# A change to a kernel

A Trainium2 kernel in raw Bass. Each change is traced through the code before it is run; then its result is given, and at the end why.

## The inputs

From the reference program:

~~~python
kernel_name = 'mk_decoder_preln_d4_seqx_r8_a1d446'
~~~

The reference program's inputs, by name, type and shape:

~~~text
x: float32 [8, 256, 128]
ctx_1024: float32 [8, 256, 128]
mask_BxS_ik0: int32 [8, 256]
mask_Bx1xSxS2_ff0: float32 [8, 1, 256, 256]
L0_attn_wq: float32 [128, 128]
L0_attn_wk: float32 [128, 128]
L0_attn_wv: float32 [128, 128]
L0_attn_wo: float32 [128, 128]
L0_attn_norm1_w: float32 [128]
L0_attn_norm2_w: float32 [128]
L0_attn_w1: float32 [512, 128]
L0_attn_w2: float32 [128, 512]
L0_attn_w3: float32 [512, 128]
L0_xattn_Wq: float32 [128, 128]
L0_xattn_bq: float32 [128]
L0_xattn_Wk: float32 [128, 128]
L0_xattn_bk: float32 [128]
L0_xattn_Wv: float32 [128, 128]
L0_xattn_bv: float32 [128]
L0_xattn_Wo: float32 [128, 128]
L0_xattn_bo: float32 [128]
L0_ffn_router_w: float32 [8, 128]
L0_ffn_router_b: float32 [8]
L0_ffn_temperature: float32 [1]
L0_ffn_wg: float32 [8, 128, 256]
L0_ffn_wp: float32 [8, 128, 256]
L0_ffn_wo: float32 [8, 256, 128]
L1_attn_qkv_w: float32 [384, 128]
L1_attn_qkv_b: float32 [384]
L1_attn_proj_w: float32 [128, 128]
L1_attn_proj_b: float32 [128]
L1_xattn_wq: float32 [128, 128]
L1_xattn_wk: float32 [128, 128]
L1_xattn_wv: float32 [128, 128]
L1_xattn_wo: float32 [128, 128]
L1_xattn_bq: float32 [128]
L1_xattn_bk: float32 [128]
L1_xattn_bv: float32 [128]
L1_xattn_bo: float32 [128]
L1_ffn_w_gate: float32 [512, 128]
L1_ffn_w_up: float32 [512, 128]
L1_ffn_w_down: float32 [128, 512]
L2_attn_Wqkv: float32 [384, 128]
L2_attn_bqkv: float32 [384]
L2_attn_gq: float32 [128]
L2_attn_gk: float32 [128]
L2_attn_Wout: float32 [128, 128]
L2_attn_bout: float32 [128]
L2_attn_gout: float32 [128]
L2_xattn_Wq: float32 [128, 1024]
L2_xattn_bq: float32 [1024]
L2_xattn_Wk: float32 [128, 1024]
L2_xattn_bk: float32 [1024]
L2_xattn_Wv: float32 [128, 1024]
L2_xattn_bv: float32 [1024]
L2_xattn_Wo: float32 [1024, 128]
L2_xattn_bo: float32 [128]
L2_ffn_gate_w: float32 [128, 8]
L2_ffn_gate_b: float32 [8]
L2_ffn_w1: float32 [8, 128, 256]
L2_ffn_b1: float32 [8, 256]
L2_ffn_w2: float32 [8, 128, 256]
L2_ffn_b2: float32 [8, 256]
L2_ffn_wg: float32 [8, 256, 256]
L2_ffn_bg: float32 [8, 256]
L2_ffn_w3: float32 [8, 256, 128]
L2_ffn_b3: float32 [8, 128]
L3_attn_qkv_w: float32 [384, 128]
L3_attn_proj_w: float32 [128, 128]
L3_attn_proj_b: float32 [128]
L3_xattn_Wq: float32 [128, 128]
L3_xattn_bq: float32 [128]
L3_xattn_Wk: float32 [128, 128]
L3_xattn_bk: float32 [128]
L3_xattn_Wv: float32 [128, 128]
L3_xattn_bv: float32 [128]
L3_xattn_Wo: float32 [128, 128]
L3_xattn_bo: float32 [128]
L3_ffn_w1: float32 [512, 128]
L3_ffn_b1: float32 [512]
L3_ffn_w2: float32 [128, 512]
L3_ffn_b2: float32 [128]
~~~

## The kernel

This version passes the check below. Parts that the changes do not touch are left out, as marked.

~~~python
# ... lines 1 to 4 stand in the diff
from concourse import mybir
P = 128
SEQS, SEQ, D = 8, 256, 128
TILES = SEQS * SEQ // P
PT = 4
PAIR = PT * P
PAIRS = TILES // PT
HEADS, HD = 16, 8
GROUPS = 4
Q_PARTS, K_PARTS = (0, 0, 1, 1, 0, 2), (0, 1, 0, 1, 2, 0)
AUG = 8 * len(Q_PARTS)
# ... lines 16 to 24 left out
SUBLAYERS = ["L0_attn", "L0_xattn", "L0_ffn", "L1_attn", "L1_xattn", "L1_ffn",
             "L2_attn", "L2_xattn", "L2_ffn", "L3_attn", "L3_xattn", "L3_ffn"]
class Link:
    def __init__(self, eng, sem):
        self.eng, self.sem, self.n = eng, sem, 0
    def tick(self, ins):
        self.n += 1
        ins.then_inc(self.sem, 1)
        return self.n
    def upto(self, n):
        self.eng.wait_ge(self.sem, n)
    def settle(self):
        self.eng.wait_ge(self.sem, self.n)
# ... lines 38 to 40 left out
class Core:
# ... lines 42 to 55 left out
        self.ps = ctx.enter_context(nc.psum_tensor("ps", [P, 8, 512], F32))
        self.lay = sb("lay", [P, 2, 3, HEADS // 2, P], BF16)
        self.keys = sb("keys", [P, 2, HEADS // 2, PAIR], BF16)
# ... lines 59 to 72 left out
        self.ident = self.c("ident")
    def c(self, name):
        o, n = self.layout["const"][name]
        return self.const[:, o:o + n]
# ... lines 77 to 92 left out
    def weights(self, k):
        region, lay = self.region(k), self.layout[SUBLAYERS[k]]
# ... lines 95 to 107 left out
def bcast(ap, axis, shape):
    return ap.unsqueeze(axis).to_broadcast(shape)
def load_weights(C, eng, k, packed):
    w = C.layout[SUBLAYERS[k]]["_width"]
    h = w // 2
    for a, b in ((0, h), (h, w)):
        eng.dma_start(C.region(k)[:, a:b], packed[SUBLAYERS[k]][:, a:b]).then_inc(C.weights_loaded[k], 16)
def start_sublayer(C, k, ks, packed, setup=None):
# ... lines 116 to 137 left out
def norm_steps(v, L, C, a, b, rows=None, mean_square=False, done=None):
# ... lines 139 to 167 left out
    C.normed_ahead = True
# ... lines 169 to 178 left out
    moments(v, L, C, [C.xt(i, t) for t in range(PT)])
# ... lines 180 to 225 left out
def split_rows(g, L, parts, middle, rest, row):
# ... lines 227 to 230 left out
    L(g.tensor_copy(parts[32:64], middle[32:64]))
    return L.tick(g.tensor_copy(parts[64:96], rest[64:96]))
# ... lines 233 to 236 left out
def turn_tiles(pe, C, bank, src, ready, done):
    for t in range(PT):
        pe.wait_ge(ready, t + 1)
        ins = pe.transpose(C.ps[:, bank, t * P:(t + 1) * P], src[:, t, :], C.ident)
# ... lines 241 to 253 left out
def attend8(C, k, ks, packed, *, cross, rope=False, causal=False, boundary=None, inner=None):
    nc, w, ps, S = C.nc, C.weights(k), C.ps, C.sem
    kk, V, maxs = C.keys, C.values, C.maxs
    GP, WINDOW = HEADS // 2, HEADS
    SLOTS = PAIRS * WINDOW
# ... lines 259 to 267 stand in the diff
    KINDS = 2 if rope else 1
    normed = C.take_normed()
    after = (lambda m: min(m, 2) + 1) if rope else (lambda m: (not normed) + (m == PAIRS - 1))
    with ExitStack() as ctx:
        sb = lambda name, shape, dt=F32: ctx.enter_context(nc.sbuf_tensor(f"{SUBLAYERS[k]}_{name}", shape, dt))
# ... lines 273 to 281 left out
        qs = sb("qs", [P, 2, GP, PAIR], BF16)
# ... lines 283 to 291 left out
        if masked:
            shape = [P, P] if causal else [P, 2, 2, 2 * SEQ]
            maskT, turnedT = (sb(n, shape, BF16) for n in ("maskT", "turnedT"))
            maskQ = sb("maskQ", [P, SEQ] if causal else shape)
# ... lines 296 to 305 left out
        half = [slice(64 * j, 64 * j + 64) for j in range(2)]
        kvT = lambda m, a=0, b=PAIR: C.ctxT[:, m * PAIR + a:m * PAIR + b] if cross else hT[:, a:b]
        xp = lambda m: C.x[:, m * PAIR:(m + 1) * PAIR]
        slot = lambda s: (s // WINDOW, s % WINDOW // GP, s % GP)
# ... lines 310 to 320 stand in the diff
        def masks_made(eng, m, name):
            if causal:
                eng.wait_ge(S("mask_ready"), 1 if name == "maskT" else 3)
            elif m:
                eng.wait_ge(S("mask_ready"), 8 * m)
            else:
                eng.wait_ge(S(f"first_{name}"), 4)
        def turn_masks(sp, m):
            masks_made(sp, m, "maskT")
            part = lambda one: one[:, :] if causal else one[:, m % 2, :, :]
            sp.dma_start(part(turnedT)[half[0]], part(maskT)[half[1]]).then_inc(S("turned_maskT"), 16)
            sp.dma_start(part(turnedT)[half[1]], part(maskT)[half[0]]).then_inc(S("turned_maskT"), 16)
        def lay_keys(eng, m):
            eng.wait_ge(S("k_parts"), m + 1)
            if m >= 2:
                eng.wait_ge(S("p_ready"), WINDOW * (m - 1))
# ... lines 337 to 353 stand in the diff
                at = ks.index(k)
                if boundary is not None:
                    sp.dma_start(bnd[:, 0, :], rowwise[0:1, 0:PAIR].to_broadcast([P, PAIR]))\
                      .then_inc(S("first_boundary"), 16)
# ... lines 358 to 367 stand in the diff
                          .then_inc(S("boundary_loaded"), 16)
# ... lines 369 to 380 stand in the diff
                def beside_maximum(p):
                    if 0 < p.tau <= SLOTS:
# ... lines 383 to 386 left out
                def first(m, n):
                    parts_free(g, m, n)
                    L(g.tensor_copy(parts(m, n, 0), full[:, n, :]))
                def remainder(m, n):
                    if not rope:
                        g.wait_ge(S(("q_full", "k_full")[n]), m + 1)
                    L(g.tensor_tensor(rest[:, n, :], full[:, n, :], parts(m, n, 0), ALU.subtract))
                def second(m, n):
                    if not rope:
                        parts_free(g, m, n)
                    L(g.tensor_copy(parts(m, n, 1), rest[:, n, :]))
                def third(m, n):
                    g.tensor_tensor(parts(m, n, 2), rest[:, n, :], parts(m, n, 1), ALU.subtract)\
# ... lines 400 to 472 left out
            def _(v):
# ... lines 474 to 517 left out
                        yield v.tensor_tensor_scan(idx[:, cols], bndf[:, cols], C.c("zeros"), 0.0, ALU.add, ALU.add)\
# ... lines 519 to 528 left out
                def values(m):
                    bv = w("bv").rearrange("p (h d) -> p h d", d=HD)
                    v.wait_ge(S("v_proj"), m + 1)
                    v.tensor_tensor(V[:, m % 2 * PT:(m % 2 + 1) * PT, :, 0:HD],
                                    ps[:, BANK_B if m else FIRST_V, :].rearrange("p (t h d) -> p t h d", t=PT, d=HD),
                                    bcast(bv, 1, [P, PT, HEADS, HD]), ALU.add).then_inc(S("v_ready"), 1)
# ... lines 535 to 539 left out
                def maximum(s):
# ... lines 541 to 544 left out
                    if masked:
                        m, b, gp = slot(s)
                        for qt in range(2):
                            n = (qt + 1) * P if causal else SEQ
                            one = maskQ[:, SEQ - n:SEQ] if causal else maskQ[:, m % 2, b, qt * SEQ:(qt + 1) * SEQ]
# ... lines 550 to 558 left out
                def add_max(s):
                    m, b, gp = slot(s)
# ... lines 561 to 563 left out
                    v.tensor_tensor(qm[:, s % 2, :], qs[:, m % 2, gp, b * SEQ:(b + 1) * SEQ], C.psb(BANK_T)[:, 0:SEQ],
                                    ALU.add).then_inc(S("max_in_q"), 1)
                def turned(n, col):
                    return ps[:, BANK_T, SEQ:2 * SEQ].rearrange("p (t j e) -> p t j e", t=2, e=32)[:, :, :, col]
                def invert(g):
                    v.wait_ge(S("pv_turned"), g + 1)
                    return L.tick(v.reciprocal(sums[:, g % 2, :, :], turned(g, HD)))
                def normalise(g, inverted):
                    m, b, h0 = g // (2 * GROUPS), g // GROUPS % 2, (g % GROUPS) * 4 * HD
# ... lines 573 to 575 left out
                    dst = att[:, t0:t0 + 2, h0:h0 + 4 * HD].rearrange("p t (j d) -> p t j d", d=HD)
                    L.upto(inverted)
                    v.tensor_tensor(dst, turned(g, slice(0, HD)), bcast(sums[:, g % 2, :, :], 3, [P, 2, 4, HD]),
# ... lines 579 to 585 left out
                def split_query():
                    if rope:
                        L(v.tensor_tensor(full[:, 0, :], rotc[:, 0, 0, :], rotc[:, 0, 1, :], ALU.add))
                        L(v.tensor_copy(parts(0, 0, 0), full[:, 0, :]))
                    else:
                        v.wait_ge(S("q_full"), 1)
                    L(v.tensor_tensor(rest[:, 0, :], full[:, 0, :], parts(0, 0, 0), ALU.subtract))
# ... lines 593 to 602 stand in the diff
                    drain(norms(0, AHEAD))
                if boundary is not None:
                    for _ in ranks(0):
# ... lines 606 to 626 left out
                for p in places:
# ... lines 628 to 630 left out
                        if m is not None:
                            side = ranks(m)
                    if s == (4 if boundary is not None else 0):
# ... lines 634 to 647 stand in the diff
                    if rope:
                        for n, a, t, angles in ((1, 0, 1, "cosK"), (1, 1, 2, "sinK"),
                                                (0, 0, 3, "cosK"), (0, 1, 4, "sinK")):
# ... lines 651 to 663 left out
                    if 0 <= s < SLOTS:
                        v.wait_ge(S("m_used"), s + 1)
                        v.tensor_tensor(rows_of(s)[:, :, :, AUG], whole(s), rows_of(s)[:, :, :, AUG + 1],
# ... lines 667 to 674 left out
                    if m is not None:
# ... lines 676 to 678 left out
                        if inner is not None:
                            v.tensor_tensor(inner[:, m * PAIR:(m + 1) * PAIR],
                                            xn[:, m * PT:(m + 1) * PT, :].rearrange("p t d -> p (t d)"),
                                            ps[:, BANK_B, :], ALU.add).then_inc(S("added"), 1)
                        else:
                            v.wait_ge(S("bo_added"), m + 1)
                            v.tensor_tensor(xp(m), xp(m), ps[:, BANK_B, :], ALU.add).then_inc(S("added"), 1)
# ... lines 686 to 689 left out
            def _(a):
# ... lines 691 to 693 left out
                def exps(s):
# ... lines 695 to 697 left out
                    if causal:
                        a.activation(probs[:, s % RING, :, 0, :], ps[:, BANK_P:BANK_P + 2, 0:SEQ], ACT.Exp,
                                     scale=HD ** -0.5)
                        a.activation(probs[:, s % RING, :, 1, P:SEQ], ps[:, BANK_P:BANK_P + 2, SEQ + P:2 * SEQ],
                                     ACT.Exp, scale=HD ** -0.5).then_inc(S("probs_ready"), 1)
# ... lines 703 to 712 left out
                def turned_in(m):
                    a.wait_ge(S("xnT_ps"), m + 1)
                    if rope:
                        if m == 1:
                            a.wait_ge(S("v_proj"), 1)
                        a.activation(hT[:, :], ps[:, BANK_A, :], ACT.Copy, scale=w("norm1")).then_inc(S("hT_ready"), 1)
                    else:
                        a.activation(hT[:, :], ps[:, BANK_A, :], ACT.Copy).then_inc(S("hT_ready"), 1)
# ... lines 721 to 725 left out
                def whole(m, n):
# ... lines 727 to 729 left out
                    a.activation(full[:, n, :], ps[:, BANK_A if m or not n else BANK_B, :], ACT.Identity,
                                 bias=w(("bq", "bk")[n]))
                def first(m, n):
                    parts_free(a, m, n)
                    a.activation(parts(m, n, 0), ps[:, BANK_A if m or not n else BANK_B, :], ACT.Identity,
# ... lines 735 to 747 left out
                else:
                    for t in range(PT):
                        centre(0, t, 0, xn[:, t, :], "xn_ready")
                    whole(0, 1)
                    first(0, 1)
# ... lines 753 to 765 stand in the diff
                    if rope:
                        m = p.early(None, 13)
                        if m is not None:
# ... lines 769 to 772 left out
                    if not odd and 0 <= g < SLOTS // 2:
# ... lines 774 to 776 left out
                        a.activation(pv[:, g % 2, :], ps[:, BANK_V, 0:SEQ], ACT.Copy).then_inc(S("pv_copied"), 1)
# ... lines 778 to 810 left out
                    if m is not None:
                        a.wait_ge(S("attT_ps"), m + 1)
                        a.activation(attT[:, :], ps[:, BANK_B, :], ACT.Copy).then_inc(S("attT_ready"), 1)
            @block.tensor
            def _(pe):
# ... lines 816 to 824 left out
                def write_mask(bank, m, b, mask, turned):
                    for out, own in ((0, True), (1, False), (1, True), (0, False)):
                        j = out if own else 1 - out
                        one = (mask if own else turned)[half[j]]
                        dst = ps[half[out], bank + j, :]
                        if causal:
                            dst = dst.rearrange("p (c n) -> p c n", n=P)[:, 0:4:3, :]
                            one = bcast(one, 1, [64, 2, P])
                        else:
                            one = one[:, m % 2, b, :]
                        pe.matmul(dst, C.identb[half[j], half[j]], one, start=True, stop=False, skip_group_check=True)
# ... lines 836 to 842 stand in the diff
                        if rope:
# ... lines 844 to 851 stand in the diff
                        pe.wait_ge(S("m_used"), s)
                    for qt in range(2):
                        q0, c = b * SEQ + qt * P, qt * SEQ
                        n = (qt + 1) * P if causal else SEQ
                        for j in range(2):
                            mm = pe.matmul(ps[:, BANK_M + j, c:c + n], qs[half[j], m % 2, gp, q0:q0 + P],
                                           kk[half[j], m % 2, gp, b * SEQ:b * SEQ + n], start=True, stop=True)
                    mm.then_inc(S("m_ready"), 1)
                def turn_max(s):
                    pe.wait_ge(S("maxs_ready"), s + 1)
                    for qt in range(2):
                        mm = pe.transpose(C.psb(BANK_T)[:, qt * P:(qt + 1) * P], maxs[:, s % 2, qt, :], C.identb[:, :])
                    mm.then_inc(S("maxT_ready"), 1)
                def prob_scores(s):
                    m, b, gp = slot(s)
# ... lines 867 to 872 left out
                    if masked:
                        write_mask(BANK_P, m, b, maskT, turnedT)
                    for kt in range(2):
                        k0, c = b * SEQ + kt * P, kt * SEQ
                        for c0, c1 in ([(0, SEQ)] if not causal else [(0, P), (P, SEQ)][kt:]):
                            for j in range(2):
                                mm = pe.matmul(ps[:, BANK_P + j, c + c0:c + c1], kk[half[j], m % 2, gp, k0:k0 + P],
# ... lines 880 to 882 left out
                def weigh_values(g, kt):
# ... lines 884 to 891 left out
                    for j in range(4):
                        mm = pe.matmul(ps[32 * j:32 * j + 32, BANK_V, q0:SEQ],
# ... lines 894 to 899 left out
                def turn_values(s, g):
# ... lines 901 to 905 left out
                    for t in range(2):
                        mm = pe.transpose(ps[:, BANK_T, SEQ + t * P:SEQ + (t + 1) * P], pv[:, g % 2, t * P:(t + 1) * P],
                                          C.ident)
                    mm.then_inc(S("pv_turned"), 1)
                def place_key(gp):
                    bank = KEY_BANKS[gp]
                    if gp == 0:
# ... lines 913 to 920 stand in the diff
                    mm.then_inc(S("keys_placed"), 1)
                def place_query(gp):
                    bank = QUERY_BANKS[gp]
                    if gp == 0:
                        pe.wait_ge(S("q_parts"), 1)
                        pe.wait_ge(S("hT_ready"), 2) if rope else pe.wait_ge(S("q_full"), 1)
                    elif bank in KEY_BANKS:
                        key_copied(pe, KEY_BANKS.index(bank))
                    elif rope:
# ... lines 930 to 937 stand in the diff
                    mm.then_inc(S("queries_placed"), 1)
                def project(m, bank, wt, src, done):
                    pe.matmul(ps[:, bank, :], w(wt), src, start=True, stop=True).then_inc(S(done), 1)
# ... lines 941 to 947 left out
                def turn_normed(m):
                    for t in range(PT):
                        pe.wait_ge(S("xn_ready"), PT * m + t + 1)
                        mm = pe.transpose(ps[:, BANK_A, t * P:(t + 1) * P], hn[:, t, :], C.ident)
                    mm.then_inc(S("xnT_ps"), 1)
                def beside(p):
# ... lines 954 to 960 stand in the diff
                            pe.wait_ge(S("added"), m - 2)
                        project_values(m, BANK_B, range(0, 2))
                        yield
                        yield project_values(m, BANK_B, range(2, PT))
# ... lines 965 to 972 left out
                    if rope:
                        for n, wt in enumerate(ROPE_WEIGHTS):
                            m = p.early(n, 13 + n)
                            if m is not None:
                                if n:
                                    pe.wait_ge(S("rotated"), 4 * m + n)
                                else:
                                    pe.wait_ge(S("hT_ready"), m + 1)
                                    if m == 1:
                                        pe.wait_ge(S("q_ready"), 1)
                                yield project(m, BANK_A, wt, hT[:, :], "qk_proj")
                    else:
                        m = p.early(4, 16)
                        if m is not None:
                            pe.wait_ge(S("hT_ready"), m + 1)
                            yield project(m, BANK_A, "wq", hT[:, :], "q_proj")
                        m = p.early(0, 8)
                        if m is not None:
                            pe.wait_ge(S("q_full"), m)
                            if m == 1:
                                pe.wait_ge(S("q_ready"), 1)
                            yield project(m, BANK_A, "wk", kvT(m), "k_proj")
                    m = p.job(8, -1)
                    if m is not None:
# ... lines 997 to 999 left out
                        for t in range(PT):
                            mm = pe.transpose(ps[:, BANK_B, t * P:(t + 1) * P], att[:, m % 2 * PT + t, :], C.ident)
                        yield mm.then_inc(S("attT_ps"), 1)
                    m = p.job(10, -1)
                    if m is not None:
                        pe.wait_ge(S("attT_ready"), m + 1)
                        for t in range(PT):
                            mm = pe.matmul(ps[:, BANK_B, t * P:(t + 1) * P], attT[:, t * P:(t + 1) * P], w("wo"),
                                           start=True, stop=True)
                        yield mm.then_inc(S("out_ready"), 1)
                if rope:
                    turn_normed(0)
                    pe.wait_ge(S("hT_ready"), 1)
                    for n, wt in enumerate(ROPE_WEIGHTS):
                        project(0, ROPE_BANKS[n], wt, hT[:, :], "qk_proj")
# ... lines 1015 to 1017 left out
                else:
                    project(0, BANK_B, "wk", kvT(0), "k_proj")
                    project_values(0, FIRST_V, range(PT))
                    turn_normed(0)
                    if boundary is not None:
# ... lines 1023 to 1029 stand in the diff
                    side = beside(p)
                    g, odd = divmod(s - 6, 2)
                    if not odd and 0 <= g < SLOTS // 2:
                        turn_values(s, g)
                    if 0 <= s - 1 < SLOTS:
                        if s == 1:
                            pe.wait_ge(S("q_ready"), 2)
                        turn_max(s - 1)
# ... lines 1038 to 1057 stand in the diff
    nc, w, ps = C.nc, C.weights(k), C.ps
    FT = 4
    PHASES, LAG = 6, 3
    with ExitStack() as ctx:
        sb = lambda name, shape, dt=F32: ctx.enter_context(nc.sbuf_tensor(f"swiglu_{name}", shape, dt))
# ... lines 1063 to 1069 left out
        with C.turn() as block:
            @block.vector
            def _(v):
                L = Link(v, C.sem("vector_step"))
                def pair(m):
                    S, r, B = sem(m), m % 2, 4 * (m % 2)
                    if m == 0 and not normed:
                        drain(norm_steps(v, L, C, 0, AHEAD, rows=y, mean_square=True))
# ... lines 1078 to 1083 left out
                    if m == 0:
                        drain(norm_steps(v, L, C, AHEAD, TILES, rows=y, mean_square=True))
# ... lines 1086 to 1170 left out
class Sorting:
    def __init__(self, C, name, nth, experts, sb):
        self.C, self.nth, self.experts = C, nth, experts
        self.lay = C.layout[name]
# ... lines 1175 to 1178 left out
        self.before = sb("before", [P, P])
# ... lines 1180 to 1188 left out
        self.slot = sb("slot", [P, G])
# ... lines 1190 to 1196 left out
        self.wt = sb("wt", [P, BUFS, self.lay["_width"]])
# ... lines 1198 to 1200 left out
    def part(self, j, name):
# ... lines 1202 to 1209 left out
    def constants(self, g):
        C, E, ready = self.C, 8, self.C.sem("constants")
# ... lines 1212 to 1217 left out
        g.tensor_tensor(self.before_b[:, :], self.before[:, :], C.ident, ALU.subtract).then_inc(ready, 1)
        g.tensor_scalar(self.lower[:, :, :], self.spread[:, :, :], 0.0, 1.0, ALU.max, ALU.min).then_inc(ready, 1)
    def ranks(self, pe, bank):
        S, n, ps = self.C.sem, TILES * 8, self.C.ps
# ... lines 1222 to 1230 left out
        C, S, E, G = self.C, self.C.sem, 8, 2 * TILES
        n, W, ps = TILES * E, HALVES * SLICES, self.C.ps
# ... lines 1233 to 1275 left out
        C, S = self.C, self.C.sem
# ... lines 1277 to 1280 left out
        S, G, W, ps = self.C.sem, 2 * TILES, HALVES * SLICES, self.C.ps
# ... lines 1282 to 1290 left out
        C, S = self.C, self.C.sem
# ... lines 1292 to 1306 left out
        C, S = self.C, self.C.sem
# ... lines 1308 to 1317 left out
        C, S = self.C, self.C.sem
# ... lines 1319 to 1325 left out
        C, S = self.C, self.C.sem
# ... lines 1327 to 1336 left out
        drain(norm_steps(v, L, C, 0, AHEAD, done=C.sem("rstd_ready")))
        v.wait_ge(C.sem("rstd_ready"), 1)
    even(0, AHEAD)
    drain(norm_steps(v, L, C, AHEAD, TILES, done=C.sem("rstd_ready")))
# ... lines 1341 to 1359 left out
    S = C.sem
# ... lines 1361 to 1384 left out
        self.C, self.nth, self.returned = C, nth, None
    def fetch(self, g, m):
        C = self.C
# ... lines 1388 to 1396 left out
        C = self.C
# ... lines 1398 to 1402 left out
        C, a, b = self.C, m * PT, (m + 1) * PT
# ... lines 1404 to 1412 left out
        C = self.C
# ... lines 1414 to 1424 left out
    nc, w, ps = C.nc, C.weights(k), C.ps
# ... lines 1426 to 1605 left out
        C.tail = Return(C, R.nth)
def top2_moe(C, k, ks, packed):
    nc, w, ps = C.nc, C.weights(k), C.ps
    E, FT, N = 8, 2, SLICE
    LOGITS, RANKS, TABLE = 7, 6, 5
    with ExitStack() as ctx:
# ... lines 1612 to 1624 left out
        with C.turn() as block:
# ... lines 1626 to 1636 left out
            def _(v):
# ... lines 1638 to 1656 left out
                def finish(j):
# ... lines 1658 to 1660 left out
                    v.tensor_tensor(R.y[:, j % 2, :].rearrange("p (h d) -> p h d", d=D),
                                    ps[:, 6 + j % 2, 0:N].rearrange("p (h d) -> p h d", d=D),
                                    bcast(R.part(j, "b3"), 1, [P, HALVES, D]), ALU.add).then_inc(S("y_ready"), 1)
# ... lines 1664 to 1670 left out
            def _(a):
# ... lines 1672 to 1675 left out
                def first(j):
                    a.wait_ge(C.routed[f"w_loaded_{j % BUFS}"], R.landed(j))
                    for f in range(FT):
# ... lines 1679 to 1681 left out
                        a.activation(a_sb[:, f, :], ps[:, 2 + f, 0:N], ACT.Identity,
                                     bias=R.part(j, "b1")[:, f:f + 1]).then_inc(S("a_ready"), 1)
                def middle(j):
                    for m in range(FT):
# ... lines 1686 to 1688 left out
                        a.activation(s_sb[:, m, :], ps[:, 4 + m, 0:N], ACT.Silu,
                                     bias=R.part(j, "bg")[:, m:m + 1]).then_inc(S("s_ready"), 1)
# ... lines 1691 to 1741 left out
        C.tail = Return(C, R.nth)
# ... lines 1743 to 1748 left out
def flow_attention(C, k, ks, packed):
    nc, w, ps = C.nc, C.weights(k), C.ps
    EPS = 1e-6
    PHASES, LAG = 12, 6
    with ExitStack() as ctx:
# ... lines 1754 to 1788 left out
        with C.turn() as block:
# ... lines 1790 to 1800 left out
            def _(v):
# ... lines 1802 to 1817 left out
                def pair(m):
# ... lines 1819 to 1846 left out
                    v.tensor_tensor(heads4(vc[:, r, :, :]), heads4(vv[:, r, :, :]),
                                    bcast(comp[:, r, :, :], 3, [P, PT, HEADS, HD]), ALU.mult).then_inc(S("vc_ready"), 1)
# ... lines 1849 to 1865 left out
                    v.tensor_tensor(heads4(att[:, r, :, :]), heads4(ps[:, B + 1, :].rearrange("p (t d) -> p t d", d=D)),
                                    bcast(factor[:, r, :, :], 3, [P, PT, HEADS, HD]), ALU.mult).then_inc(S("att_ready"), 1)
# ... lines 1868 to 1877 left out
            def _(a):
                def crossed(dst, src, done):
                    for s in range(2):
                        a.activation(dst[:, :, 1 - s, :], src[:, :, s, :], ACT.Copy, bias=EPS).then_inc(done, 1)
# ... lines 1882 to 1999 left out
def relu_attention(C, k, ks, packed):
    nc, w, ps = C.nc, C.weights(k), C.ps
# ... lines 2002 to 2004 left out
    with ExitStack() as ctx:
# ... lines 2006 to 2041 left out
        with C.turn() as block:
# ... lines 2043 to 2193 left out
            def _(pe):
                def pair(m):
# ... lines 2196 to 2209 left out
                    for e, wt in enumerate(("q", "q_swapped")):
                        pe.matmul(ps[:, B + 1 + e, :], w(wt), hT[:, r, :], start=True, stop=True).then_inc(S("q_proj"), 1)
# ... lines 2212 to 2258 left out
    nc, w, ps = C.nc, C.weights(k), C.ps
# ... lines 2260 to 2444 left out
def bit_ffn(C, k, ks, packed):
    nc, w, ps = C.nc, C.weights(k), C.ps
    F, FT = 4 * D, 4
    PHASES, LAG = 7, 4
    with ExitStack() as ctx:
# ... lines 2450 to 2454 left out
        wt = sb("wt", [P, 3, F])
# ... lines 2456 to 2475 left out
        with C.turn() as block:
# ... lines 2477 to 2480 left out
            def _(v):
# ... lines 2482 to 2492 left out
                def pair(m):
# ... lines 2494 to 2517 left out
                    for half in range(2):
# ... lines 2519 to 2524 left out
                        v.wait_ge(S("h_ready"), 2 * half + 2)
# ... lines 2526 to 2552 left out
            def _(a):
                a.preload_act_table_set("silu_and_others")
                def pair(m):
                    S, r, B = sem(m), m % 2, 4 * (m % 2)
                    def round_half(half):
                        two = slice(2 * half, 2 * half + 2)
                        a.wait_ge(S("h_scales"), half + 1)
                        if half:
                            a.wait_ge(S("hq_ready"), half)
# ... lines 2562 to 2564 left out
                        a.wait_ge(S("h_rounded"), 2 * half + 2)
# ... lines 2566 to 2597 left out
                    for half in range(2):
                        a.wait_ge(S("hqT_ps"), half + 1)
# ... lines 2600 to 2603 left out
            def _(pe):
                def pair(m):
# ... lines 2606 to 2628 left out
                    for half in range(2):
                        pe.wait_ge(S("hq_ready"), half + 1)
# ... lines 2631 to 2646 left out
def int8_ffn(C, k, ks, packed, out):
    nc, w, ps = C.nc, C.weights(k), C.ps
    F, FT, EPS = 4 * D, 4, 1e-8
    HALF = PT
    normed = C.take_normed()
    with ExitStack() as ctx:
# ... lines 2653 to 2678 left out
        with C.turn() as block:
# ... lines 2680 to 2791 left out
            def _(pe):
# ... lines 2793 to 2806 left out
                pe.transpose(ps[:, 6, 0:P], rowmax[:, 0:1].to_broadcast([P, P]), C.ident).then_inc(S("max_turned"), 1)
# ... lines 2808 to 2820 left out
                pe.transpose(ps[:, 6, 0:P], rowmax[:, 1:2].to_broadcast([P, P]), C.ident).then_inc(S("max_turned"), 1)
# ... lines 2822 to 2842 left out
def wide_attention(C, k, ks, packed, maskd):
    nc, w, S, ps = C.nc, C.weights(k), C.sem, C.ps
    DK, M = 64, 8
    SLOTS = SEQS * M
    BANK_S, BANK_T, BANK_V, BANK_A, BANK_B = 0, 2, 4, 6, 7
    QK = 6
    FIRST_BANKS, FIRST_ADDS = (BANK_T, BANK_T + 1, BANK_V, BANK_V + 1), (-1, 0, 1, 1)
    half = [slice(DK * j, DK * j + DK) for j in range(2)]
    with ExitStack() as ctx:
# ... lines 2852 to 2857 left out
        kk = sb("k", [P, 4, SEQ])
        bq = sb("bq", [P, M])
        V = sb("v", [P, 2, 2, M * P])
# ... lines 2861 to 2876 left out
        with C.turn() as block:
# ... lines 2878 to 2896 left out
            def _(v):
# ... lines 2898 to 2906 left out
                for p in places:
# ... lines 2908 to 2930 left out
                    if 0 <= s - 1 < SLOTS:
# ... lines 2932 to 2936 left out
                        for j in range(2):
                            for qt in range(2):
                                one = pr[:, r % 3, j, qt, :]
# ... lines 2940 to 2958 left out
                    if m is not None:
                        v.wait_ge(S("out_ready"), m + 1)
                        v.wait_ge(S("bo_added"), m + 1)
                        v.tensor_tensor(xp(m), xp(m), ps[:, BANK_B, 0:SEQ], ALU.add).then_inc(S("added"), 1)
# ... lines 2963 to 2967 left out
            def _(a):
# ... lines 2969 to 2971 left out
                for p in places:
# ... lines 2973 to 2981 left out
                    if m is not None:
                        a.wait_ge(S("hT_ps"), m + 1)
                        a.activation(hT[:, :], ps[:, BANK_B, 0:SEQ], ACT.Copy).then_inc(S("hT_ready"), 1)
# ... lines 2985 to 3014 left out
            def _(pe):
# ... lines 3016 to 3055 left out
                def beside(p):
# ... lines 3057 to 3090 left out
                    for t in range(2):
                        m = p.job(6 + t, -1)
                        if m is not None:
# ... lines 3094 to 3097 left out
                            for u in range(M):
                                mm = pe.matmul(ps[:, BANK_B, t * P:(t + 1) * P], attT[:, m % 2, u, t * P:(t + 1) * P],
# ... lines 3100 to 3114 left out
                    for _ in side:
                        pass
def decoder(nc, xd, ctxTd, boundary, maskd, packed, layout, out, normed, expert_out, ks):
# ... lines 3118 to 3128 stand in the diff
                sp.dma_start(C.const[:, :], packed["const"]).then_inc(C.const_loaded, 16)
                sp.dma_start(C.x[:, :].rearrange("p (t d) -> p t d", d=D),
                             xd.rearrange("(t p) d -> p t d", p=P)).then_inc(C.loaded, 16)
# ... lines 3132 to 3134 left out
            def _(g):
                L = Link(g, C.sem("pool_step"))
                g.memset(C.lay[:, 1, :, :, :], 0.0).then_inc(C.sem("lay_cleared"), 1)
                L.tick(g.memset(C.maxs[:], 0.0))
# ... lines 3139 to 3154 stand in the diff
            @block.scalar
            def _(a):
# ... lines 3157 to 3164 stand in the diff
            0: lambda k: self_attention0(C, k, ks, packed),
            1: lambda k: attend8(C, k, ks, packed, cross=True),
            2: lambda k: sinkhorn_moe(C, k, ks, packed),
# ... lines 3168 to 3190 left out
def self_attention0(C, k, ks, packed):
    with C.nc.sbuf_tensor("inner", [P, TILES * D], F32) as inner:
        attend8(C, k, ks, packed, cross=False, rope=True, causal=True, inner=inner)
# ... lines 3194 to 3200 stand in the diff
    return np.broadcast_to(b.reshape(1, -1), (P, b.size))
def tiles(wt):
    return np.ascontiguousarray(wt.reshape(-1, P, wt.shape[1]).transpose(1, 0, 2)).reshape(P, -1)
def columns(b):
    return np.ascontiguousarray(b.reshape(-1, P).T)
def constants():
    f = np.float32
    r = np.arange(P)
    head = r // HD
    pos = np.arange(SEQ, dtype=np.float32)
    kd = (np.arange(HD) // 2).astype(np.float32)
    ang = pos[:, None] / np.power(f(10000.0), f(2.0) * kd / f(HD))
    cos, sin = np.cos(ang).astype(f), np.sin(ang).astype(f)
    sin = sin * np.where(np.arange(HD) % 2 == 0, -1.0, 1.0).astype(f)
# ... lines 3215 to 3221 stand in the diff
    aug[:, AUG:AUG + 2] = 1.0
    return {
        "ident": np.eye(P, dtype=f), "ones": np.ones((P, P), f), "zeros": np.zeros((P, SEQ), f),
        "causalT": np.where(r[:, None] > r[None, :], NEG, 0.0).astype(f),
        "block": (head[:, None] == head[None, :]).astype(f),
        "heads": (head[:, None] == np.arange(HEADS)[None, :]).astype(f),
        "position": np.stack([r, r + P], 1).astype(f),
        "aug": aug.reshape(P, 1),
# ... lines 3230 to 3232 left out
        "first": rows(np.arange(8, 0, -1).astype(f)),
        "iota": rows(np.arange(P).astype(f)),
    }
def pack(a):
    def attn(pre, wq, wk, wv, wo, bq, bk, bv, bo, transpose):
        t = (lambda m: a[pre + m].T) if transpose else (lambda m: a[pre + m])
        return {"wq": by_rows(t(wq)), "wk": by_rows(t(wk)), "wv": t(wv), "wo": t(wo),
                "bq": columns(by_rows(a[pre + bq].reshape(1, -1))), "bk": columns(by_rows(a[pre + bk].reshape(1, -1))),
                "bv": rows(a[pre + bv]), "bo": rows(a[pre + bo])}
    def by_expert(m):
        e, kk, n = m.shape
        return m.reshape(e, kk // P, P, n).transpose(0, 2, 1, 3).reshape(e * P, -1)
    def bias_by_expert(b):
        return b.reshape(b.shape[0], -1, P).transpose(0, 2, 1).reshape(b.shape[0] * P, -1)
    l2q, l2k, l2v = np.split(a["L2_attn_Wqkv"].T, 3, axis=1)
    l2bq, l2bk, l2bv = np.split(a["L2_attn_bqkv"].reshape(1, -1), 3, axis=1)
    parts = {
# ... lines 3250 to 3284 left out
    for name, part in parts.items():
# ... lines 3286 to 3317 left out
~~~

## The check

Each version is built for the chip and then run in the instruction-level simulator with its race detector on. The run must end, and the outputs must be finite and agree with the reference within bounds. A version can fail by a data race, a semaphore race, a deadlock, NaN or inf, wrong values, a read of memory that it has not written, or a refusal by the build. The simulator fills memory that was never written with NaN and refuses most reads of bytes that still belong to an earlier tile. The race detector takes semaphore waits and drains, with what follows from them, as order. Queue order serves between TensorE's matmuls and transposes, except in the row-tile case below; on another engine it does not order a compute instruction's write after an earlier compute instruction's read, whatever the distance. It also counts as data races, when nothing orders them, two engines on one PSUM bank and 32-partition quadrant, reads included; two matmuls from different row tiles of one tiling mode into one bank and quadrant; and two Pool instructions in which different Q7 cores both read or both write the same 16 partitions, the cores being counted from each operand's start partition. A wait on an engine's compute instruction covers its earlier compute instructions. Most reads of SBUF or PSUM bytes last written under another tensor's name are refused, padding included.

## Change 1, to the kernel above

~~~diff
--- before.py
+++ after.py
@@ -1,4 +1,5 @@
 import itertools
+from itertools import product
 from contextlib import ExitStack, contextmanager
 import numpy as np
 import concourse.bass as bass
@@ -259,9 +260,9 @@
     RING = 4
     BANK_M, BANK_P, BANK_T, BANK_V, BANK_A, BANK_B = 0, 2, 4, 5, 6, 7
     masked = boundary is not None or causal
-    KEY_BANKS = (BANK_P, BANK_P + 1, BANK_T, BANK_V, BANK_P, BANK_P + 1, BANK_P, BANK_P + 1)
-    KEYS_AT = (-2, -2, -1, -1)
-    QUERY_BANKS = (BANK_A, BANK_T, BANK_V, BANK_B, BANK_V, BANK_V, BANK_B, BANK_B)
+    PLACED = GP // 2
+    KEY_BANKS = (BANK_P, BANK_P + 1, BANK_T, BANK_V)
+    QUERY_BANKS = (BANK_A, BANK_T, BANK_V, BANK_B)
     QUERIES_AT = -2
     ROPE_BANKS = (BANK_A, BANK_B, BANK_M, BANK_M + 1)
     FIRST_V = BANK_T if rope else BANK_M
@@ -310,11 +311,23 @@
         parts = lambda m, n, part: (q_parts, k_parts)[n][:, m % 2, part, :]
         def parts_free(eng, m, n):
             if m == 2:
-                eng.wait_ge(S(("queries_placed", "keys_placed")[n]), GP)
-            elif m > 2:
-                eng.wait_ge(S(("q_laid", "k_laid")[n]), 192 * (m - 2))
+                eng.wait_ge(S(("queries_placed", "keys_placed")[n]), PLACED)
+            if m >= 2:
+                eng.wait_ge(S(("q_laid", "k_laid")[n]), laid(m - 2))
         def key_copied(eng, gp):
-            eng.wait_ge(S("later_keys" if gp >= GP // 2 else "early_keys"), gp % (GP // 2) + 1)
+            if gp < PLACED:
+                eng.wait_ge(S("early_keys"), gp + 1)
+            else:
+                eng.wait_ge(S("k_laid"), laid(0))
+        def query_copied(eng, gp):
+            if gp < PLACED:
+                eng.wait_ge(S("q_ready"), gp + 1)
+            else:
+                eng.wait_ge(S("q_laid"), laid(0))
+        def unplaced(m):
+            return range(2) if m else (1,)
+        def laid(m):
+            return 192 + 384 * m
         places = [Place(tau, WINDOW, PAIRS) for tau in range(-WINDOW, SLOTS + 13)]
         def rope_bank(m, n):
             return ROPE_BANKS[0 if m else n]
@@ -337,17 +350,23 @@
             for part_slot, part in enumerate(K_PARTS):
                 for j in range(2):
                     r0 = 64 * j + HD * part_slot
-                    eng.dma_start(kk[r0:r0 + HD, m % 2, :, :], parts(m, 1, part)[half[j]]).then_inc(S("k_laid"), 16)
+                    for h in unplaced(m):
+                        rows = slice(64 * j + 32 * h, 64 * j + 32 * h + 32)
+                        eng.dma_start(kk[r0:r0 + HD, m % 2, PLACED * h:PLACED * (h + 1), :], parts(m, 1, part)[rows])\
+                           .then_inc(S("k_laid"), 16)
         def lay_queries(eng, m):
             eng.wait_ge(S("q_parts"), m + 1)
-            if m == 1:
-                eng.wait_ge(S("rows_cleared"), 32)
+            if m < 2:
+                eng.wait_ge(S("rows_cleared"), 64)
             else:
                 eng.wait_ge(S("max_in_q"), WINDOW * (m - 1))
             for part_slot, part in enumerate(Q_PARTS):
                 for j in range(2):
                     r0 = 64 * j + HD * part_slot
-                    eng.dma_start(qs[r0:r0 + HD, m % 2, :, :], parts(m, 0, part)[half[j]]).then_inc(S("q_laid"), 16)
+                    for h in unplaced(m):
+                        rows = slice(64 * j + 32 * h, 64 * j + 32 * h + 32)
+                        eng.dma_start(qs[r0:r0 + HD, m % 2, PLACED * h:PLACED * (h + 1), :], parts(m, 0, part)[rows])\
+                           .then_inc(S("q_laid"), 16)
         with C.turn() as block:
             @block.sync
             def _(sp):
@@ -358,10 +377,12 @@
                     sp.dma_start(bndc[:, :], columnwise).then_inc(S("columns_loaded"), 16)
                 if at + 1 < len(ks):
                     load_weights(C, sp, ks[at + 1], packed)
-                for j in range(2):
-                    r = slice(64 * j + AUG, 64 * j + 64)
-                    sp.dma_start(qs[r, 1, :, :], bcast(C.c("zeros").bitcast(BF16)[r], 1, [64 - AUG, GP, PAIR]))\
-                      .then_inc(S("rows_cleared"), 16)
+                for m in range(2):
+                    for j in range(2):
+                        r, g0 = slice(64 * j + AUG, 64 * j + 64), PLACED * unplaced(m)[0]
+                        sp.dma_start(qs[r, m, g0:GP, :], bcast(C.c("zeros").bitcast(BF16)[r], 1,
+                                                               [64 - AUG, GP - g0, PAIR]))\
+                          .then_inc(S("rows_cleared"), 16)
                 if boundary is not None:
                     for m in range(1, PAIRS):
                         sp.dma_start(bnd[:, m, :], rowwise[0:1, m * PAIR:(m + 1) * PAIR].to_broadcast([P, PAIR]))\
@@ -369,12 +390,10 @@
                 if causal:
                     turn_masks(sp, 0)
                 for m in range(PAIRS):
-                    if m:
-                        lay_keys(sp, m)
+                    lay_keys(sp, m)
                     if boundary is not None:
                         turn_masks(sp, m)
-                    if m:
-                        lay_queries(sp, m)
+                    lay_queries(sp, m)
             @block.gpsimd
             def _(g):
                 L = Link(g, S("pool_step"))
@@ -593,10 +612,6 @@
                     L(v.tensor_copy(parts(0, 0, 1), rest[:, 0, :]))
                     v.tensor_tensor(parts(0, 0, 2), rest[:, 0, :], parts(0, 0, 1), ALU.subtract)\
                      .then_inc(S("q_parts"), 1)
-                def copy_key(gp):
-                    v.wait_ge(S("keys_placed"), gp + 1)
-                    v.tensor_scalar(kk[:, 0, gp, :], ps[:, KEY_BANKS[gp], :], C.c("aug")[:, 0:1], None, ALU.add)\
-                     .then_inc(S("later_keys"), 1)
                 if rope:
                     drain(norms(0, PT))
                 elif not normed:
@@ -634,14 +649,8 @@
                         side = norms(2 * PT if rope else AHEAD, TILES)
                     if s == SLOTS:
                         side = norms_for_next(v, L, C, S("added"), PAIRS - 1, rows=inner, mean_square=rope)
-                    for n, t in enumerate(KEYS_AT):
-                        if s == t + 1 and t == KEYS_AT[0]:
-                            copy_key(GP // 2 + n)
                     if 0 <= s < SLOTS:
                         maximum(s)
-                    for n, t in enumerate(KEYS_AT):
-                        if s == t + 1 and t != KEYS_AT[0]:
-                            copy_key(GP // 2 + n)
                     next(side, None)
                     if 0 <= s - 1 < SLOTS:
                         add_max(s - 1)
@@ -753,13 +762,13 @@
                     turned_in(0)
                     whole(0, 0)
                     first(0, 0)
-                for gp in range(GP // 2):
+                for gp in range(PLACED):
                     a.wait_ge(S("keys_placed"), gp + 1)
                     a.activation(kk[:, 0, gp, :], ps[:, KEY_BANKS[gp], :], ACT.Identity, bias=C.c("aug")[:, 0:1])\
                      .then_inc(S("early_keys"), 1)
                 for p in places:
                     s = p.tau
-                    if 0 <= s - QUERIES_AT - 1 < GP:
+                    if 0 <= s - QUERIES_AT - 1 < PLACED:
                         gp = s - QUERIES_AT - 1
                         a.wait_ge(S("queries_placed"), gp + 1)
                         a.activation(qs[:, 0, gp, :], ps[:, QUERY_BANKS[gp], :], ACT.Copy).then_inc(S("q_ready"), 1)
@@ -836,7 +845,7 @@
                 def max_scores(s):
                     m, b, gp = slot(s)
                     if s < GP:
-                        pe.wait_ge(S("q_ready"), gp + 1)
+                        query_copied(pe, gp)
                         key_copied(pe, gp)
                     if s == 0:
                         pe.wait_ge(S("v_ready"), 1)
@@ -844,8 +853,8 @@
                             pe.wait_ge(S("rotated"), 4)
                     if s % WINDOW == 0:
                         if m:
-                            pe.wait_ge(S("k_laid"), 192 * m)
-                            pe.wait_ge(S("q_laid"), 192 * m)
+                            pe.wait_ge(S("k_laid"), laid(m))
+                            pe.wait_ge(S("q_laid"), laid(m))
                         if boundary is not None and s == 0:
                             pe.wait_ge(S("ends_ready"), 1)
                     if s:
@@ -913,8 +922,6 @@
                         pe.wait_ge(S("k_parts"), 1)
                     if bank == FIRST_V:
                         pe.wait_ge(S("v_ready"), 1)
-                    if bank in KEY_BANKS[:gp]:
-                        key_copied(pe, gp - 1 - KEY_BANKS[:gp][::-1].index(bank))
                     for part in range(3):
                         mm = pe.matmul(ps[:, bank, :], C.lay[:, 1, part, gp, :], parts(0, 1, part), start=part == 0,
                                        stop=part == 2)
@@ -930,8 +937,6 @@
                         pe.wait_ge(S("rotated"), 2)
                     else:
                         pe.wait_ge(S("k_full"), 1)
-                    if bank in QUERY_BANKS[:gp]:
-                        pe.wait_ge(S("q_ready"), gp - QUERY_BANKS[:gp][::-1].index(bank))
                     for part in range(3):
                         mm = pe.matmul(ps[:, bank, :], C.lay[:, 0, part, gp, :], parts(0, 0, part),
                                        start=part == 0, stop=part == 2)
@@ -954,7 +959,7 @@
                     m = p.job(6, 1, 1)
                     if m is not None:
                         if m == 1:
-                            pe.wait_ge(S("q_ready"), GP)
+                            pe.wait_ge(S("q_ready"), PLACED)
                         else:
                             pe.wait_ge(S("v_ready"), m)
                         if m >= 3:
@@ -1023,7 +1028,7 @@
                         count_ends()
                     pe.wait_ge(S("hT_ready"), 1)
                     project(0, BANK_A, "wq", hT[:, :], "q_proj")
-                for gp in range(GP // 2):
+                for gp in range(PLACED):
                     place_key(gp)
                 for p in places:
                     s = p.tau
@@ -1038,20 +1043,15 @@
                     g, odd = divmod(s - 5, 2)
                     if not odd and 0 <= g < SLOTS // 2:
                         if g == 0:
-                            pe.wait_ge(S("q_ready"), 5)
+                            pe.wait_ge(S("q_ready"), 3)
                         weigh_values(g, 0)
                         weigh_values(g, 1)
                     if 0 <= s + 1 < SLOTS:
                         max_scores(s + 1)
                     if 0 <= s - 1 < SLOTS:
-                        if s == 1:
-                            key_copied(pe, GP - 1)
                         prob_scores(s - 1)
-                    if 0 <= s - QUERIES_AT < GP:
+                    if 0 <= s - QUERIES_AT < PLACED:
                         place_query(s - QUERIES_AT)
-                    for n, t in enumerate(KEYS_AT):
-                        if s == t:
-                            place_key(GP // 2 + n)
                     for _ in side:
                         pass
 def swiglu(C, k, y):
@@ -3118,11 +3118,12 @@
     with ExitStack() as ctx:
         C = Core(nc, ctx, layout, ks)
         C.normed, C.expert_out = normed, expert_out
-        def lay_rows(n, slot):
+        def lay_rows(n, slot, h):
             part = (Q_PARTS, K_PARTS)[n][slot]
-            dst = C.lay[:, n, part, :, :].rearrange("p g (j r) -> p g j r", r=64)
-            return (dst[:, :, :, HD * slot:HD * (slot + 1)],
-                    C.ident.rearrange("p (j d g) -> p g j d", j=2, d=HD))
+            g0 = h * HEADS // 4
+            dst = C.lay[:, n, part, g0:g0 + HEADS // 4, :].rearrange("p g (j r) -> p g j r", r=64)
+            one = C.ident.rearrange("p (j h n) -> p j h n", j=2, h=2)[:, :, h, :]
+            return dst[:, :, :, HD * slot:HD * (slot + 1)], one.rearrange("p j (d g) -> p g j d", d=HD)
         with C.turn() as block:
             @block.sync
             def _(sp):
@@ -3139,16 +3140,18 @@
                 L.tick(g.memset(C.values[:, :, :, HD:HD + 1], 1.0))
                 L(g.memset(C.values[:, :, :, HD + 1:32], 0.0))
                 L(g.memset(C.keys[96:128, 1, :, :], 1.0))
+                L(g.memset(C.keys[96:128, 0, HEADS // 4:, :], 1.0))
             @block.vector
             def _(v):
                 L = Link(v, C.sem("vector_step"))
                 v.memset(C.lay[:, 0, :, :, :], 0.0).then_inc(C.sem("lay_cleared"), 1)
                 L.tick(v.memset(C.keys[32:64, 1, :, :], 1.0))
+                L.tick(v.memset(C.keys[32:64, 0, HEADS // 4:, :], 1.0))
                 v.wait_ge(C.const_loaded, 16)
                 v.wait_ge(C.sem("lay_cleared"), 2)
                 L.tick(v.tensor_copy(C.identb[:, :], C.ident))
-                for slot in range(len(K_PARTS)):
-                    dst, one = lay_rows(1, slot)
+                for slot, h in product(range(len(K_PARTS)), range(2)):
+                    dst, one = lay_rows(1, slot, h)
                     L.tick(v.tensor_copy(dst, one))
                 L.settle()
                 v.wait_ge(C.loaded, 16)
@@ -3157,8 +3160,8 @@
                 L = Link(a, C.sem("scalar_step"))
                 a.wait_ge(C.const_loaded, 16)
                 a.wait_ge(C.sem("lay_cleared"), 2)
-                for slot in range(len(Q_PARTS)):
-                    dst, one = lay_rows(0, slot)
+                for slot, h in product(range(len(Q_PARTS)), range(2)):
+                    dst, one = lay_rows(0, slot, h)
                     L.tick(a.activation(dst, one, ACT.Copy))
                 L.settle()
         run = {
@@ -3194,7 +3197,7 @@
         swiglu(C, k, inner)
 KS = list(range(12))
 def by_rows(wt):
-    return np.ascontiguousarray(wt.reshape(wt.shape[0], HEADS // 2, 2, HD).transpose(0, 2, 3, 1)).reshape(wt.shape)
+    return np.ascontiguousarray(wt.reshape(wt.shape[0], 2, HEADS // 4, 2, HD).transpose(0, 3, 1, 4, 2)).reshape(wt.shape)
 def swapped(wt):
     return np.ascontiguousarray(wt.reshape(wt.shape[0], -1, 2)[:, :, ::-1]).reshape(wt.shape)
 def rows(b):
@@ -3215,7 +3218,7 @@
     def feature_major(tab):
         return np.tile(tab.T, (HEADS, 2))
     def row_major(tab):
-        return np.tile(np.repeat(tab.T, HEADS // 2, axis=0), (2, 2))
+        return np.tile(np.repeat(tab.T, HEADS // 4, axis=0), (4, 2))
     def token_major(tab):
         return np.tile(tab.reshape(2, P, 1, HD), (1, 1, HEADS, 1)).transpose(1, 0, 2, 3).reshape(P, 2 * D)
     aug = np.zeros((2, 64), f)
~~~

### Trace

1. The diff, in order.
- `product` import.
- Bank tuples cut to 4; `PLACED = GP // 2` = 4; `KEYS_AT` removed.
- `parts_free`, `key_copied`, new `query_copied`, `unplaced`, `laid`.
- `lay_keys`/`lay_queries`: h-split DMAs on `k_laid`, `q_laid`; `rows_cleared` 64.
- SP: slot 0 of `qs` also cleared; `lay_keys(sp, 0)` and `lay_queries(sp, 0)` run.
- Vector `copy_key` removed; ACT copies 4 keys and 4 queries.
- PE waits: `query_copied`, `laid(m)`, `q_ready` PLACED, `q_ready` 3; `key_copied(pe, GP - 1)` removed.
- `lay_rows` takes h; two new memsets of `C.keys` slot 0.
- `by_rows` and `row_major` reordered.

2. Row order. `by_rows` reshapes to (in, h 2, g 4, j 2, d 8) and transposes to (in, j, h, d, g), so row = 64j + 32h + 4d + g. The head is 8h + 2g + j, which equals 2·gp + j with gp = 4h + g. Slot numbering is therefore unchanged. `row_major` repeats each d 4 times (32 rows) and tiles by 4, giving d = (row % 32) // 4, which agrees.

3. `lay_rows`. Ident columns are split (j h n), h is picked, and n is split (d g). Shape [P, 4, 2, 8] goes into `dst` for gp 4h..4h+3 at rows 64j + 8·slot + d. Both sides match, and both h values are written, so no column of `lay` is lost.

4. The DMA. Source rows 64j+32h..+32 by 512 are read as (d, g, 512); the destination is `kk[r0:r0 + HD, m % 2, 4h:4h+4, :]` = [8, 4, 512]. Element order agrees at 16384 each. Dim 0 carries the partitions on both sides, as the Trainium skill requires of SBUF DMAs.

5. Semaphore totals. m = 0: 6·2·1·16 = 192. Each later m: 6·2·2·16 = 384. `laid` gives 192, 576, 960, 1344, matching. `rows_cleared`: four DMAs, 64, and both m = 0 and m = 1 wait for all of them.

6. Are the augmented rows of slot 0 written? ACT used to supply them for all eight gp through the `aug` bias. Now gp 4..7 get DMA rows 0..47 and 64..111. Rows 48..63 and 112..127 come from the new memsets of [32:64] and [96:128] to 1.0. Rows 50..63 hold ones instead of zeros, as slot 1 already does; the matching `qs` rows are cleared to 0, so the product is 0. Clears: m = 0 covers gp 4..7, m = 1 covers gp 0..7; ACT writes gp 0..3 of slot 0, disjoint. The zero source is [16, 256] fp32 seen as 512 bf16 = PAIR.

7. Who orders reads of gp 4..7? `max_scores(4)` at tau 3 takes `query_copied` → `q_laid` ≥ 192 and `key_copied` → `k_laid` ≥ 192. SP waited `rows_cleared` 64 before issuing the query DMAs, so the clears are covered as well. `prob_scores` and `add_max` follow these through PE order and `m_ready`.

8. Removed bank waits.
- BANK_P and BANK_P+1 hold keys 0 and 1; `max_scores(0)` and `max_scores(1)` wait `early_keys` 1 and 2, before `prob_scores(0)` at tau 1.
- BANK_T holds key 2, then query 1: `place_query(1)` waits `early_keys` 3, and `turn_max(0)` waits `q_ready` 2.
- BANK_V holds key 3, then query 2: `early_keys` 4, then `weigh_values(0)` waits `q_ready` 3.
- BANK_B holds query 3; values of m = 1 wait `q_ready` 4.
No bank is left open by these lines.

9. Timing of queries. `place_query(gp)` runs at tau gp−2, ACT copies at gp−1, and `max_scores(gp)` is at gp−1. The last is gp 3 at tau 1, copied at tau 2, needed at tau 2. ACT needs only `queries_placed` 4, given by PE at tau 1, so no cycle arises.

10. SP queue order. Now `lay_keys(0)` precedes `turn_masks(0)` in the boundary form. It waits `k_parts` 1, which PE also needs for `place_key(0)`; `lay_queries(0)` waits `q_parts` 1, needed for `place_query(0)`. Both come before tau 0 and no printed line makes them depend on masks. No deadlock is seen.

11. Reuse. `lay_keys(2)` waits `p_ready` 16, after PE has passed `k_laid` 192 and 576 (`max_scores(16)` at tau 15 precedes `prob_scores(15)` at tau 16). `parts_free(3)` waiting for 576 is therefore not met by pair 2's increments. For m = 2 both `keys_placed` 4 and 192 are awaited.

12. Can `k_laid` ≥ 192 at tau 3 be met by pair 1's DMAs? `lay_keys(1)` waits only `k_parts` 2. The Trainium skill warns that two DMAs in flight on one semaphore can satisfy a count early. Pair 1's `wk` has `p.early(0, 8)`; the definition is left out, but reads as tau 0 for m = 1. Order would need `k_parts` 2 to come after PE's tau 3. Pool's `beside_maximum` acts for `0 < p.tau <= SLOTS`, but its wait and the places of `remainder`, `second` and `third` are left out. If `third(1, 1)` sits at tau 5 or later behind a wait on the maximum of its place, it is ordered; earlier, it is a semaphore race.

13. The same question for `q_laid`. Without rope, `wq` of m = 1 is at `p.early(4, 16)`, after tau 3 in PE order. With rope, the Vector table lists `(0, 1, 4, "sinK")`, and that rotation follows `maximum(s)` at tau 4, which follows `max_scores(4)`. Queries close on that reading of `early`.

14. For keys with rope, the second rotation has place 2, and an add, a copy, a subtract, a copy and a subtract remain before `k_parts` 2, probably over several places. The printed lines neither close nor open it.

15. Weighing: layout, counts, banks and clears close. The riskiest access is PE's read of `kk` slot 0, gp 4..7, held by `eng.wait_ge(S("k_laid"), laid(0))`. Its one doubt is a semaphore race with `lay_keys(1)`, resting on unseen places. The forecast is a pass, with that race the main alternative.

Verdict before the run: it passes the check (chance of passing: 60 in 100).

### Result

The version passed the check. It also gave the right result on a Trainium2 chip.

## Why change 1 passed

A near version failed with a semaphore race:

~~~text
SemaphoreRace: SP (I-149) waits for semaphore $146 rows_cleared >= 32, which can be met by SP (I-127) (incremented it to 16), SP (I-128) (incremented it to 32) and also by SP (I-129) (incremented it to 48), SP (I-130) (incremented it to 64): on hardware the wait may pass after either.
~~~

From that version to this one (the hunks that bear on the fault; 9 others are left out):

~~~diff
--- before.py
+++ after.py
@@ -349,10 +351,12 @@
                 for j in range(2):
                     r0 = 64 * j + HD * part_slot
-                    gps, rows = unplaced(m, j)
-                    eng.dma_start(kk[r0:r0 + HD, m % 2, gps, :], parts(m, 1, part)[rows]).then_inc(S("k_laid"), 16)
+                    for h in unplaced(m):
+                        rows = slice(64 * j + 32 * h, 64 * j + 32 * h + 32)
+                        eng.dma_start(kk[r0:r0 + HD, m % 2, PLACED * h:PLACED * (h + 1), :], parts(m, 1, part)[rows])\
+                           .then_inc(S("k_laid"), 16)
         def lay_queries(eng, m):
             eng.wait_ge(S("q_parts"), m + 1)
             if m < 2:
-                eng.wait_ge(S("rows_cleared"), 32 * (m + 1))
+                eng.wait_ge(S("rows_cleared"), 64)
             else:
                 eng.wait_ge(S("max_in_q"), WINDOW * (m - 1))
@@ -374,7 +380,7 @@
                 for m in range(2):
                     for j in range(2):
-                        r, gps = slice(64 * j + AUG, 64 * j + 64), unplaced(m, j)[0]
-                        sp.dma_start(qs[r, m, gps, :], bcast(C.c("zeros").bitcast(BF16)[r], 1,
-                                                             [64 - AUG, gps.stop - gps.start, PAIR]))\
+                        r, g0 = slice(64 * j + AUG, 64 * j + 64), PLACED * unplaced(m)[0]
+                        sp.dma_start(qs[r, m, g0:GP, :], bcast(C.c("zeros").bitcast(BF16)[r], 1,
+                                                               [64 - AUG, GP - g0, PAIR]))\
                           .then_inc(S("rows_cleared"), 16)
                 if boundary is not None:
~~~

The easy place to break is `rows_cleared`. This change raises its zeroing DMAs from two to four, all issued on SP before any `lay_queries`. The passing line is `eng.wait_ge(S("rows_cleared"), 64)` for both m = 0 and m = 1: 4·16 = 64 is the whole count, so it cannot be met while a clear is outstanding.

The near version waited `32 * (m + 1)`, which is 32 for m = 0. The message shows I-127 and I-128 can meet that, but I-129 and I-130 can too. The four are likely the clears, the first two slot 0's; the message does not name buffers. The rule is in the message and in the Trainium skill's DMA page: in-flight DMAs sharing a semaphore can fill an earlier one's count, since a queue does not order completions. A pass after the wrong pair could leave `qs` rows of slot 0, gp 4 to 7, uncleared against key rows holding 1.0 (not run).

The kernel before the change had two clears and waited 32 at m = 1, already the full total.

For `k_laid` and `q_laid`, `laid(m)` = 192 + 384·m is the full count through pair m: 192, 576, 960, 1344.

The trace in hindsight. The forecast was right. Step 5 decided it: four DMAs, 64, awaited by both pairs; step 7 carries that order to the reads of gp 4 to 7. One sentence of step 6 is false: before the change ACT added the `aug` bias to slot 0's keys only for gp 0 to 3, while Vector's `copy_key` added it for gp 4 to 7. Step 8 is incomplete: it omits query 0 in BANK_A, whose reuse by the m = 1 projection is held by `pe.wait_ge(S("q_ready"), 1)`. Steps 12 to 14 rested on a guess about `early` and on left-out Pool and Vector lines. The pass settles for the simulator that pair 1's increments do not race the waits for 192; the printed lines still do not show which wait orders them. Step 12's "waits only" holds for `lay_keys(1)` itself, though SP reaches it after `lay_queries(0)`, with its `q_parts` and `rows_cleared` waits.

To carry over. When a change adds DMAs to a semaphore and issues them all before its first wait, check that each wait asks for the full total: a count for the first few can be met by the later ones.
